# A change to a kernel

A Trainium2 kernel in raw Bass. Each change is traced through the code before it is run; then its result is given, and at the end why.

## The inputs

From the reference program:

~~~python
kernel_name = 'mk_gnn_preln_d4_gnn_r16_73e607'
~~~

The reference program's inputs, by name, type and shape:

~~~text
x: float32 [625, 512]
src: int32 [10625]
dst: int32 [10625]
edge_attr_64: float32 [10625, 64]
edge_type_2: int32 [10625]
L0_gnn_basis1: float32 [30, 512, 512]
L0_gnn_att1: float32 [2, 30]
L0_gnn_gate_w1: float32 [2, 512, 1]
L0_gnn_root1: float32 [512, 512]
L0_gnn_bias1: float32 [512]
L0_gnn_basis2: float32 [30, 512, 512]
L0_gnn_att2: float32 [2, 30]
L0_gnn_gate_w2: float32 [2, 512, 1]
L0_gnn_root2: float32 [512, 512]
L0_gnn_bias2: float32 [512]
L1_gnn_W_gcn: float32 [512, 512]
L1_gnn_b_gcn: float32 [512]
L1_gnn_W_dense: float32 [512, 512]
L1_gnn_b_dense: float32 [512]
L2_gnn_W1: float32 [1088, 512]
L2_gnn_b1: float32 [512]
L2_gnn_W2: float32 [512, 512]
L2_gnn_b2: float32 [512]
L2_gnn_W3: float32 [1024, 512]
L2_gnn_b3: float32 [512]
L2_gnn_W4: float32 [512, 512]
L2_gnn_b4: float32 [512]
L2_gnn_gamma: float32 [512]
L2_gnn_beta: float32 [512]
L3_gnn_W: float32 [512, 1024]
L3_gnn_b: float32 [512]
~~~

## The kernel

This version passes the check below. Parts that the changes do not touch are left out, as marked.

~~~python
import itertools
from contextlib import ExitStack
import numpy as np
import concourse.bass as bass
from concourse import mybir
F32 = mybir.dt.float32
F32R = mybir.dt.float32r
BF16 = mybir.dt.bfloat16
FP16 = mybir.dt.float16
I32 = mybir.dt.int32
ALU = mybir.AluOpType
ACT = mybir.ActivationFunctionType
AX_X = mybir.AxisListType.X
P = 128
N = 625
E = 10625
D = 512
ED = 64
NB = 30
NT = -(-N // P)
NP = NT * P
KT = D // P
ET = -(-E // P)
HALF = NP // 2
SUB = 28
# ... lines 26 to 28 left out
CLAMP = 1e9
NG = NT + 1
NS = ET + NT - 2
# ... lines 32 to 38 stand in the diff
def gnn_stack(nc, a, out):
    ctx = ExitStack()
    with ctx:
        def sb(name, shape, dt, where=ctx):
            return where.enter_context(nc.sbuf_tensor(name, shape, dt))
        TURN = (2, 3)
        sems = {}
        def sem(name):
            if name not in sems:
                sems[name] = nc.alloc_semaphore(name)
            return sems[name]
# ... lines 50 to 52 left out
            nc.all_engine_barrier()
        def above_zero(v):
            return not isinstance(v, int) or v > 0
# ... lines 56 to 62 stand in the diff
        PS = ctx.enter_context(nc.psum_tensor("PS", [P, 8, 512], F32))
        x_rows = sb("x_rows", [P, NT, D], F32)
        h_rows = sb("h_rows", [P, NT, D], F32)
        hT = sb("hT", [P, KT, NP], F32)
        ident = sb("ident", [P, P], F32)
        slot_of_col = sb("slot_of_col", [P, P], F32)
        chunk_of = sb("chunk_of", [1, 2, SC], I32)
# ... lines 70 to 74 left out
        def newton_rsqrt(dve, name, n, v, r0, tmp, r):
            nc.vector.tensor_tensor(tmp, r0, r0, ALU.mult).then_inc(sem(name), 1)
            dve.wait_ge(sem(name), n + 1)
            nc.vector.tensor_tensor(r, tmp, v, ALU.mult).then_inc(sem(name), 1)
            dve.wait_ge(sem(name), n + 2)
            nc.vector.tensor_scalar(tmp, r, -0.5, 1.5, ALU.mult, ALU.add).then_inc(sem(name), 1)
            dve.wait_ge(sem(name), n + 3)
            nc.vector.tensor_tensor(r, r0, tmp, ALU.mult).then_inc(sem(name), 1)
# ... lines 83 to 86 left out
        def norm_stats_dve(dve, q, src, ready=None):
            for c in range(NT):
                if ready:
                    dve.wait_ge(sem(ready), c + 1)
                nc.vector.bn_stats(stats[:, c, :], src[:, c, :]).then_inc(sem("norm_bn"), 1)
            for c in range(NT):
                dve.wait_ge(sem("norm_bn"), 2 * NT * q + c + 1)
                nc.vector.bn_aggr(moments[:, c, :], stats[:, c, :]).then_inc(sem("norm_bn"), 1)
            dve.wait_ge(sem("norm_bn"), 2 * NT * (q + 1))
            nc.vector.tensor_scalar(var_eps, moments[:, :, 1], EPS, None, ALU.add).then_inc(sem("norm_var"), 1)
        def norm_act(act, q):
            act.wait_ge(sem("norm_var"), q + 1)
            nc.scalar.activation(ln_var, var_eps, ACT.Ln).then_inc(sem("norm_ln"), 1)
            act.wait_ge(sem("norm_ln"), q + 1)
            nc.scalar.activation(rs0, ln_var, ACT.Exp, scale=-0.5).then_inc(sem("norm_est"), 1)
        def norm_rows_dve(dve, q, src, dst, relu=None):
            dve.wait_ge(sem("norm_est"), q + 1)
            newton_rsqrt(dve, "norm_newton", 4 * q, var_eps, rs0, rtmp, rstd)
            for c in range(NT):
                nc.vector.tensor_scalar(dst[:, c, :], src[:, c, :], moments[:, c, 0:1], rstd[:, c:c + 1],
                                        ALU.subtract, ALU.mult).then_inc(sem("norm_rows"), 1)
            if relu:
                for c in range(NT):
                    dve.wait_ge(sem("norm_rows"), NT * q + c + 1)
                    nc.vector.tensor_scalar(dst[:, c, :], dst[:, c, :], 0.0, None, ALU.max).then_inc(sem(relu), 1)
# ... lines 112 to 124 left out
        def rows_pe(pe, tag, terms, banks):
            for c in range(NT):
                if above_zero(c + 1 - len(banks)):
                    pe.wait_ge(sem(tag + "_ev"), c + 1 - len(banks))
                for n, (l, r) in enumerate(terms):
# ... lines 130 to 132 left out
        rec5_src = sb("rec5_src", [P, ET, 2], F32)
        slot_row = sb("slot_row", [P, 2, ET], I32)
        counts_rec = sb("counts_rec", [P, 2 * NT * NP], F32)
# ... lines 136 to 142 stand in the diff
            w_rel = [sb(f"w_rel{l}", [P, 2, KT, D], F32, early) for l in range(2)]
            ring1 = sb("ring1", [P, RING1, 4 * D], F32, early)
            ring2 = sb("ring2", [P, RING2, LOW * D], F32, early)
            y_more = sb("y_more", [P, 2, D], F32, early)
            stage = sb("stage", [P, STAGE, D], F32, early)
            root = sb("root", [P, KT, D], F32, early)
# ... lines 149 to 156 stand in the diff
            ends = sb("ends", [P, 2, ET], F32, early)
            kind = sb("kind", [P, ET], F32, early)
            att_col = [sb(f"att_col{l}", [QROWS, 2], F32, early) for l in range(2)]
            quarter = sb("quarter", [QROWS, 4], F32, early)
            mixer = [sb(f"mixer{l}", [QROWS, 32], F32, early) for l in range(2)]
            att2 = sb("att2", [P, 2 * NB], F32, early)
            gate_cols = sb("gate_cols", [P, KT, 4], F32, early)
            bgcn_col = sb("bgcn_col", [P, KT], F32, early)
            rec3_src = sb("rec3_src", [P, SUB, REC], F32, early)
            place = sb("place", [P, 2, ET], F32, early)
# ... lines 167 to 169 left out
            earlier = sb("earlier", [P, P], BF16, early)
            earlier_tile = sb("earlier_tile", [P, ET + 1], BF16, early)
            one_col = sb("one_col", [P, 1], BF16, early)
            sort_space = w_rel[1][:].rearrange("p r k o -> p (r k o)")
            sort_at = list(itertools.accumulate([0, NG * P, NG * ET, NG * (ET + 1), 2 * ET, 2 * ET, 2 * ET, 2 * SC, 2 * NG, 2 * NG, 2 * NG, NG, 2 * ET, 4 * SC, SC // 8, D // 2]))
# ... lines 175 to 178 left out
            group, slot, slot_tile = (part(j).rearrange("p (d t) -> p d t", d=2) for j in (3, 4, 5))
            chunk_f = part(6).rearrange("p (d t) -> p d t", d=2)
            tiles_of, first_tile, first_slot = (part(j).rearrange("p (d k) -> p d k", d=2) for j in (7, 8, 9))
            group_id = part(10)
            values = part(11).rearrange("p (j t) -> p j t", j=2)
            by_chunk = part(12).rearrange("p (j t) -> p j t", j=4)
# ... lines 185 to 191 stand in the diff
            def y(r, c):
                n = 2 * c + r
                return y_more[:, n, :] if n < 2 else ring1[:, 3 - (n - 2) // 4, (n - 2) % 4 * D:((n - 2) % 4 + 1) * D]
            bias1, bias2, bdense_row, b1_row = (rows_in[:, j, :] for j in range(4))
            deg, ln_deg, dinv0, dtmp, dinv = (small2[:, j, :] for j in range(5))
            SIDE, SORT_BANK, MOVE_BANK = 7, 5, 6
# ... lines 198 to 220 stand in the diff
            def _(pe):
                def solo(name):
                    if side:
                        pe.wait_ge(sem("side_ev"), len(side))
                    side[name] = len(side)
                    return SIDE
                def turn(name, alone):
                    n = len(side)
                    pe.wait_ge(sem("side_ev"), max(n - 2, alone))
# ... lines 230 to 237 stand in the diff
                        pe.wait_ge(sem("packing"), NT * g)
                        pe.wait_ge(sem("packed"), NT * g)
# ... lines 240 to 251 stand in the diff
                                     start=False, stop=False, skip_group_check=True).then_inc(sem("hot_used"), 1)
                def tile_sums():
                    pe.wait_ge(sem("in_group"), 3)
# ... lines 255 to 266 left out
                def mix(n, bank):
                    pe.wait_ge(sem(f"basis_in{slot_of[n]}"), 16 * times[n] + 16)
                    for c in range(4):
                        m = nc.tensor.matmul(PS[32 * c:32 * c + 32, bank, :], mixer[n // COLS1][:], ring1[0:QROWS, slot_of[n], c * D:(c + 1) * D],
                                             start=True, stop=True)
                    m.then_inc(sem("side_mm"), 1)
# ... lines 273 to 311 left out
                for e in range(ET):
# ... lines 313 to 316 left out
                    if e in T0_AT:
# ... lines 318 to 320 left out
                        turn_rows(c, solo(("T0", c)))
                    if e == G0_AT:
                        pe.wait_ge(sem("gate_in"), 16)
                        gates(0, range(NT), solo("G0"))
                    if e in R0_SORT:
                        c = R0_SORT.index(e)
                        pe.wait_ge(sem("root_in"), 16)
                        product(c, root, solo(("R0", c))).then_inc(sem("side_mm"), 1)
                pe.wait_ge(sem("words"), 1)
                for t in range(NS):
# ... lines 331 to 335 left out
                    if t in MIX_COUNT:
                        n = SORT_MIXED + MIX_COUNT.index(t)
                        mix(n, solo(piece(n)))
# ... lines 339 to 345 stand in the diff
                        pe.wait_ge(sem("packed"), 3 * NT)
                    product(c, w_rel[0][:, r, :, :], solo(("Y0", r, c)) if n < 2 else turn(("Y0", r, c), alone)).then_inc(sem("side_mm"), 1)
# ... lines 348 to 354 stand in the diff
                for c in range(NT):
                    gathered(c, 0)
                    if c:
                        pe.wait_ge(sem("h1"), c)
                        turn_rows(c - 1, turn(("T1", c - 1), alone))
                for c in range(NT):
                    if c == 1:
                        pe.wait_ge(sem("h1"), NT)
                        turn_rows(NT - 1, turn(("T1", NT - 1), alone))
                    pe.wait_ge(sem("side_ev"), side["T1", c] + 1)
                    gates(1, (c,), turn(("G1", c), alone))
                    if c == 0:
                        pe.wait_ge(sem("w_rel2_in"), 32)
                        pe.wait_ge(sem("summed2"), 2 * NB)
                    for r in range(2):
                        product(c, w_rel[1][:, r, :, :], turn(("Y1", r, c), alone)).then_inc(sem("side_mm"), 1)
# ... lines 371 to 373 left out
                pe.wait_ge(sem("side_ev"), side["Y1", 1, NT - 1] + 1)
# ... lines 375 to 399 left out
                pe.wait_ge(sem("side_ev"), side["both", KT - 1] + 1)
                for c in range(NT):
                    pe.wait_ge(sem("side_ev"), side["T2", c] + 1)
                    product(c, w_both, turn(("YL", c), alone)).then_inc(sem("side_mm"), 1)
                pe.wait_ge(sem("adj"), NT)
                for c in range(NT):
                    pe.wait_ge(sem("x1"), c + 1)
                    for s in range(NT):
                        if c == 0:
                            pe.wait_ge(sem("side_ev"), side["YL", s] + 1)
# ... lines 410 to 415 left out
                for c in range(NT):
                    pe.wait_ge(sem("side_ev"), side["T3", c] + 1)
                    product(c, w_ij[0], turn(("tab0", c), alone)).then_inc(sem("side_mm"), 1)
# ... lines 419 to 424 left out
            def _(sp):
                w_of = lambda name: a[name].rearrange("(k p) o -> p k o", p=P)
                def load(n):
                    if last_in[n] is not None:
                        sp.wait_ge(sem("side_mm"), side[piece(last_in[n])] + 1)
                    src = a["basis1_rows"][n] if n < COLS1 else a["basis2_rows"][n - COLS1]
                    sp.dma_start(ring1[0:QROWS, slot_of[n], :], src).then_inc(sem(f"basis_in{slot_of[n]}"), 16)
                def store(n):
                    scratch, cols, j = (w1_dram, COLS1, n) if n < COLS1 else (w2_dram, COLS2, n - COLS1)
                    sp.wait_ge(sem("side_ev"), side[piece(n + 1)] + 1)
                    for c in range(4):
                        sp.dma_start(scratch[:, cols * c + j:cols * c + j + 2, :],
                                     stage[32 * c:32 * c + 8, n % STAGE:n % STAGE + 2, :]).then_inc(sem(f"w_out{n // 2 % (STAGE // 2)}"), 16)
                def load_low(b):
                    if b >= RING2:
                        sp.wait_ge(sem("summed2"), 2 * (b - RING2) + 2)
                    else:
                        sp.wait_ge(sem("pad_out"), 48)
                    sp.dma_start(ring2[:, b % RING2, :], a["basis2_low"][b]).then_inc(sem(f"low_in{b % RING2}"), 16)
                sp.dma_start(idx[:], a["edge_ends"]).then_inc(sem("idx_in"), 16)
                sp.dma_start(node_of_col[:], a["in_node_of_col"].broadcast_to((P, NP))).then_inc(sem("cols_in"), 16)
# ... lines 446 to 450 left out
                sp.dma_start(slot_of_col[:], a["in_slot_of_col"].broadcast_to((P, P))).then_inc(sem("slots_in"), 16)
# ... lines 452 to 454 left out
                sp.dma_start(x_rows[:, 0:NT - 1, :], a["in_x"][0:(NT - 1) * P, :]
                             .rearrange("(c p) f -> p c f", p=P)).then_inc(sem("x_in"), 16)
                sp.wait_ge(sem("x_zero"), 1)
                sp.dma_start(x_rows[0:N - (NT - 1) * P, NT - 1, :], a["in_x"][(NT - 1) * P:N, :]).then_inc(sem("x_in"), 16)
# ... lines 459 to 462 left out
                for n in range(RING1, COLS1 + COLS2):
                    load(n)
                    if n == W1_BEFORE:
                        for h in range(STAGE // 2):
                            sp.wait_ge(sem(f"w_out{h}"), 64 * pairs_of(h, COLS1))
                        sp.dma_start(w_rel[0][:].rearrange("p r k o -> p (r k) o"),
                                     w1_dram.rearrange("q p o -> p q o")).then_inc(sem("w_rel1_in"), 16)
                    if n % 2:
                        store(n - 5)
                    if n == 6:
# ... lines 473 to 491 stand in the diff
                sp.dma_start(root[:], w_of("L0_gnn_root2")).then_inc(sem("root_in"), 16)
                sp.wait_ge(sem("side_mm"), side["Y0", 1, NT - 1] + 1)
                for r in range(2):
                    sp.dma_start(w_ij[r], a["L2_gnn_W1"][r * D:(r + 1) * D, :]
                                 .rearrange("(k p) o -> p k o", p=P)).then_inc(sem("w_ij_in"), 16)
                sp.wait_ge(sem("summed2"), 2 * NB)
                sp.dma_start(w_gcnT, a["w_gcnT"].rearrange("(k p) o -> p k o", p=P)).then_inc(sem("dense_in"), 16)
                sp.dma_start(w_dense, w_of("L1_gnn_W_dense")).then_inc(sem("dense_in"), 16)
# ... lines 500 to 503 left out
                for c in range(NT):
                    sp.wait_ge(sem("side_ev"), side["tab0", c] + 1)
# ... lines 506 to 510 left out
            def _(pool):
# ... lines 512 to 517 left out
                nc.gpsimd.memset(x_rows[:, NT - 1, :], 0.0).then_inc(sem("x_zero"), 1)
                nc.gpsimd.memset(blank, 0.0).then_inc(sem("blank"), 1)
                pool.wait_ge(sem("blank"), 1)
                for h in range(2):
# ... lines 522 to 532 stand in the diff
                    if p < 2:
                        pool.wait_ge(sem("sorted1"), 16 * SUB * (p + 1))
                        pool.dma_start(rec3_src[:], a["edge_rec"][:, part_of(p + 1), :]).then_inc(sem(f"rec3_in{p + 1}"), 16)
# ... lines 536 to 538 left out
            def _(dve):
                def move_hots(e):
                    if e >= HOT:
# ... lines 542 to 562 stand in the diff
                                            ALU.is_equal).then_inc(sem("one_hot"), 1)
                    nc.vector.tensor_scalar(is_src[:, t % HOT, :], node_of_col[:], by_chunk[:, 2, t:t + 1], by_chunk[:, 3, t:t + 1],
                                            ALU.is_equal, ALU.mult).then_inc(sem("one_hot"), 1)
                def groups():
# ... lines 567 to 571 left out
                    nc.vector.tensor_scalar(group, ends[:], 1.0 / P, -255.0 / 512, ALU.mult, ALU.add).then_inc(sem("group"), 1)
                    dve.wait_ge(sem("group"), 1)
                    nc.vector.tensor_scalar(group, group, ROUND, -ROUND, ALU.add, ALU.add).then_inc(sem("group"), 1)
                    dve.wait_ge(sem("group"), 2)
                    dve.wait_ge(sem("group_id"), 1)
                    dve.wait_ge(sem("in_group"), 1)
                    for d in range(2):
                        nc.vector.tensor_tensor(in_group[:, d, :, 0:ET], group[:, d, :].unsqueeze(1).broadcast_to((P, NG, ET)),
# ... lines 580 to 586 stand in the diff
                def records():
                    nc.vector.tensor_copy(rec5_src[:, :, 0].bitcast(I32), idx[:, :, 1]).then_inc(sem("rec_set"), 1)
                    nc.vector.tensor_scalar(rec5_src[:, :, 1], place[:, 0, :], 1.0, None, ALU.add).then_inc(sem("rec_set"), 1)
                    dve.wait_ge(sem("rec3_in0"), 16)
                    nc.vector.tensor_scalar(rec3_src[:, :, 2], place[:, 1, part_of(0)], 1.0, None, ALU.add).then_inc(sem("rec_set"), 1)
                def pack_chunks():
                    digit = chunk_f[:, 1, :].rearrange("p (j i) -> p j i", i=8)
                    dve.wait_ge(sem("chunk_f"), 4)
                    for i in range(7, -1, -1):
                        if i == 7:
                            nc.vector.tensor_copy(words_f, digit[:, :, i]).then_inc(sem("word_step"), 1)
                        else:
# ... lines 599 to 607 stand in the diff
                                          PS[0:ET, SORT_BANK, 0:2 * NG].unsqueeze(2).broadcast_to((ET, 2 * NG, P))).then_inc(sem("per_tile"), 1)
                    dve.wait_ge(sem("first_tile"), 1)
                    nc.vector.memset(first_tile[:, :, NG - 1], float(NS)).then_inc(sem("first_tile"), 1)
                def slots(d):
                    n, k, v = tiles_of[:, d, :], slot[:, d, :], slot_tile[:, d, :]
                    rank = PS[:, SORT_BANK, 0:NG * (ET + 1)].rearrange("p (k t) -> p k t", k=NG)
                    dve.wait_ge(sem("ranked"), 2 - d)
                    step = sem(f"slot_step{d}")
                    nc.vector.tensor_scalar(n, rank[:, :, ET], 1.0 / P, (P - 1) / P - 255.0 / 512, ALU.mult, ALU.add).then_inc(step, 1)
                    dve.wait_ge(step, 1)
                    nc.vector.tensor_scalar(n, n, ROUND, -ROUND, ALU.add, ALU.add).then_inc(step, 1)
                    dve.wait_ge(step, 2)
                    for j in range(1, NT):
                        nc.vector.tensor_tensor(first_tile[:, d, j:j + 1], first_tile[:, d, j - 1:j], tiles_of[:, d, j - 1:j],
                                                ALU.add).then_inc(step, 1)
                        dve.wait_ge(step, 2 + j)
                    dve.wait_ge(sem("first_tile"), 2)
                    nc.vector.tensor_scalar(first_slot[:, d, :], first_tile[:, d, :], float(P), None, ALU.mult).then_inc(step, 1)
                    dve.wait_ge(step, 7)
                    nc.vector.tensor_tensor(ranks, rank[:, :, 0:ET], first_slot[:, d, :].unsqueeze(2).broadcast_to((P, NG, ET)),
                                            ALU.add).then_inc(sem("rank_read"), 1)
                    dve.wait_ge(sem("rank_read"), 2 - d)
                    nc.vector.tensor_tensor(ranks, ranks, in_group[:, d, :, 0:ET], ALU.mult).then_inc(step, 1)
                    dve.wait_ge(step, 8)
                    nc.vector.tensor_reduce(k, ranks.rearrange("p k t -> p t k"), AX_X, ALU.add).then_inc(step, 1)
                    dve.wait_ge(step, 9)
                    nc.vector.tensor_scalar(v, k, 1.0 / P, -255.0 / 512, ALU.mult, ALU.add).then_inc(step, 1)
                    dve.wait_ge(step, 10)
                    nc.vector.tensor_scalar(v, v, ROUND, -ROUND, ALU.add, ALU.add).then_inc(step, 1)
                    dve.wait_ge(step, 11)
                    nc.vector.scalar_tensor_tensor(k, v, -float(P), k, ALU.mult, ALU.add).then_inc(step, 1)
                    dve.wait_ge(step, 12)
                    nc.vector.scalar_tensor_tensor(ranks[:, 0, :], k, float(SC), v, ALU.mult, ALU.add).then_inc(step, 1)
                    dve.wait_ge(step, 13)
                    nc.vector.tensor_copy(slot_row[:, d, :], ranks[:, 0, :]).then_inc(sem(f"slot_row{d}"), 1)
                def chunks(d):
                    f = chunk_f[:, d, :]
                    for j in range(1, NT):
                        if j == 1:
                            nc.vector.tensor_scalar(f, slot_of_col[:, 0:SC], first_tile[:, d, j:j + 1], None, ALU.is_gt).then_inc(sem("chunk_f"), 1)
                        else:
                            dve.wait_ge(sem("chunk_f"), 4 * (1 - d) + j - 1)
                            nc.vector.scalar_tensor_tensor(f, slot_of_col[:, 0:SC], first_tile[:, d, j:j + 1], f,
                                                           ALU.is_gt, ALU.add).then_inc(sem("chunk_f"), 1)
                    dve.wait_ge(sem("chunk_f"), 4 * (2 - d))
                    nc.vector.tensor_copy(chunk_of[0:1, d, :], f[0:1, :]).then_inc(sem("chunk_of"), 1)
                def unpack(g, c):
# ... lines 655 to 659 left out
                    nc.vector.tensor_scalar(w, v, 1.0 / PACK, -(PART * P / 2) / PACK, ALU.mult, ALU.add).then_inc(sem("ones_part"), 1)
# ... lines 661 to 663 left out
                    if g == 0:
                        nc.vector.scalar_tensor_tensor(counts[0][:, c, :], w, -PACK, v, ALU.mult, ALU.add).then_inc(sem("counts"), 1)
                    else:
                        dve.wait_ge(sem("counts"), n - NT + 1)
                        nc.vector.tensor_tensor(counts[1][:, c, :], counts[1][:, c, :], w, ALU.add).then_inc(sem("ones_read"), 1)
                        nc.vector.scalar_tensor_tensor(v, w, -PACK, v, ALU.mult, ALU.add).then_inc(sem("ones_read"), 1)
                        dve.wait_ge(sem("ones_read"), 2 * (n - NT) + 2)
                        nc.vector.tensor_tensor(counts[0][:, c, :], counts[0][:, c, :], v, ALU.add).then_inc(sem("counts"), 1)
                def sum2(n):
                    b, r = n // 2, n % 2
                    dve.wait_ge(sem(f"low_in{b % RING2}"), 16 * (b // RING2) + 16)
                    w = w_rel[1][:, r, 0:LOW, :].rearrange("p k o -> p (k o)")
                    scale = att2[:, r * NB + b:r * NB + b + 1]
                    if b == 0:
                        nc.vector.tensor_scalar(w, ring2[:, b % RING2, :], scale, None, ALU.mult).then_inc(sem("summed2"), 1)
                    else:
                        dve.wait_ge(sem("summed2"), n - 1)
                        nc.vector.scalar_tensor_tensor(w, ring2[:, b % RING2, :], scale, w, ALU.mult, ALU.add).then_inc(sem("summed2"), 1)
                def gate(name, n, cols):
                    dve.wait_ge(sem("side_ev"), side[name] + 1)
# ... lines 684 to 686 left out
                def norm_chunk(q, c):
                    s = NT * q + c
                    nc.vector.bn_stats(stats[:, c, :], x_rows[:, c, :]).then_inc(sem("chunk_bn"), 1)
# ... lines 690 to 695 left out
                    nc.vector.tensor_scalar(h_rows[:, c, :], x_rows[:, c, :], moments[:, c, 0:1], rstd[:, c:c + 1],
                                            ALU.subtract, ALU.mult).then_inc(sem("chunk_rows"), 1)
                dve.wait_ge(sem("idx_in"), 16)
                nc.vector.tensor_copy(ends[:, 0, :], idx[:, :, 0]).then_inc(sem("keys"), 1)
                nc.vector.tensor_copy(ends[:, 1, :], idx[:, :, 1]).then_inc(sem("keys"), 1)
                dve.wait_ge(sem("type_in"), 16)
                nc.vector.tensor_copy(kind[:], etype).then_inc(sem("keys"), 1)
                dve.wait_ge(sem("keys"), 3)
                nc.vector.tensor_scalar(kind[:], kind[:], 0.0, None, ALU.not_equal).then_inc(sem("keys"), 1)
# ... lines 705 to 710 left out
                for l in range(2):
                    for r in range(2):
                        nc.vector.tensor_scalar(mixer[l][:, 4 * r:4 * r + 4], quarter[:], att_col[l][:, r:r + 1], None,
                                                ALU.mult).then_inc(sem("mixer"), 1)
                nc.vector.memset(two[:], 2.0).then_inc(sem("two"), 1)
                nc.vector.memset(none, 0.0).then_inc(sem("zeros"), 1)
# ... lines 717 to 735 stand in the diff
                    for c in range(NT):
                        if t == PART + 5 + 2 * c:
# ... lines 738 to 747 stand in the diff
                for c in range(NT):
                    dve.wait_ge(sem("side_ev"), side["R0", c] + 1)
                    nc.vector.tensor_tensor(h_rows[:, c, :], h_rows[:, c, :], bias1, ALU.add).then_inc(sem("r0_bias"), 1)
                done = 0
                for c in range(NT):
                    for n in range(done, done + SUM2_BEFORE_H1[c]):
                        sum2(n)
                    done += SUM2_BEFORE_H1[c]
                    dve.wait_ge(sem("r0_bias"), c + 1)
                    dve.wait_ge(sem("o0_mm"), c + 1)
# ... lines 758 to 764 stand in the diff
                        for m in range(NT):
                            nc.vector.tensor_tensor(x_rows[:, m, :], x_rows[:, m, :], bias2, ALU.add).then_inc(sem("xb"), 1)
                nc.vector.tensor_tensor(all_edges[:], counts[0], counts[1], ALU.add).then_inc(sem("all_edges"), 1)
# ... lines 768 to 770 left out
                dve.wait_ge(sem("w_rel2_in"), 32)
                for k in range(KT):
                    nc.vector.tensor_scalar(bgcn_rep[:, k, :], slot_of_col[:], 0.0, bgcn_col[:, k:k + 1], ALU.mult,
# ... lines 774 to 778 left out
                for c in range(NT):
                    dve.wait_ge(sem("o1_mm"), c + 1)
                    dve.wait_ge(sem("xb"), c + 1)
                    nc.vector.tensor_tensor(x_rows[:, c, :], x_rows[:, c, :], PS[:, c, :], ALU.add).then_inc(sem("x1"), 1)
                    dve.wait_ge(sem("x1"), c + 1)
                    norm_chunk(0, c)
                for s in range(NT):
                    dve.wait_ge(sem("side_ev"), side["adj", (NT + 1) * s // 4] + 1)
                    own = adj[:, s, s * P:(s + 1) * P]
                    nc.vector.tensor_tensor(own, own, ident[:], ALU.add).then_inc(sem("adj"), 1)
                dve.wait_ge(sem("side_ev"), side["shift"] + 1)
                nc.vector.tensor_tensor(shift_row, shift_row, bdense_row, ALU.add).then_inc(sem("shift"), 1)
                dve.wait_ge(sem("shift"), 1)
                for c in range(NT):
                    dve.wait_ge(sem("chunk_rows"), c + 1)
                    nc.vector.tensor_tensor(x_rows[:, c, :], x_rows[:, c, :], shift_row, ALU.add).then_inc(sem("xs"), 1)
                for c in range(NT):
                    dve.wait_ge(sem("xs"), c + 1)
                    dve.wait_ge(sem("oL_mm"), c + 1)
                    if c == 0:
                        dve.wait_ge(sem("side_mm"), side["T2", NT - 1] + 1)
                    nc.vector.scalar_tensor_tensor(x_rows[:, c, :], PS[:, c, :], dinv[:, c:c + 1], x_rows[:, c, :],
                                                   ALU.mult, ALU.add).then_inc(sem("x2"), 1)
# ... lines 802 to 806 left out
                for c in range(NT):
                    dve.wait_ge(sem("side_mm"), side["T3", c] + 1)
                    nc.vector.tensor_scalar(h_rows[:, c, :], h_rows[:, c, :], 0.0, None, ALU.max).then_inc(sem("h3"), 1)
            @block.scalar
            def _(act):
                alone = side["Y0", 1, 0] + 1
# ... lines 813 to 816 left out
                def keep_stage(name, s):
                    bank = turned(name)
                    if s >= STAGE:
                        act.wait_ge(sem(f"w_out{s // 2 % (STAGE // 2)}"), 64 * (s // STAGE))
                    nc.scalar.copy(stage[:, s % STAGE, :], PS[:, bank, :]).then_inc(sem("side_ev"), 1)
                def pack(g):
                    act.wait_ge(sem("hot_used"), ET + PART * (g + 1))
# ... lines 824 to 828 left out
                    for c in range(NT):
                        bank, at = TAIL_OF(c)
                        nc.scalar.copy(packed[:, c, 512:NP], PS[:, bank, at:at + TAIL]).then_inc(sem("packed"), 1)
# ... lines 832 to 848 left out
                    nc.scalar.activation(ln_var[:, c:c + 1], var_eps[:, c:c + 1], ACT.Ln).then_inc(sem("chunk_ln"), 1)
                    act.wait_ge(sem("chunk_ln"), s + 1)
                    nc.scalar.activation(rs0[:, c:c + 1], ln_var[:, c:c + 1], ACT.Exp, scale=-0.5).then_inc(sem("chunk_est"), 1)
# ... lines 852 to 859 stand in the diff
                    if e in T0_AT:
                        c = T0_AT.index(e)
                        keep_turned(("T0", c), c, True)
                    if e == G0_AT:
                        gate_exp("G0", slice(0, 2 * NT))
                    if e in R0_SORT:
                        c = R0_SORT.index(e)
                        keep_product(("R0", c), h_rows[:, c, :])
                for t in range(NS):
                    if t % PART == PART - 1:
                        pack(t // PART)
                    if t in MIX_COUNT:
                        n = SORT_MIXED + MIX_COUNT.index(t)
                        keep_stage(piece(n), n)
                    if t in R0_COUNT:
                        c = len(R0_SORT) + R0_COUNT.index(t)
                        keep_product(("R0", c), h_rows[:, c, :])
                act.wait_ge(sem("gate"), 1)
                for n, (r, c) in enumerate(Y0):
                    keep_product(("Y0", r, c), y(r, c), gate_e[:, 2 * c + r:2 * c + r + 1])
# ... lines 880 to 931 left out
        with p3:
# ... lines 933 to 955 left out
            def _(sp):
# ... lines 957 to 966 left out
                sp.dma_start(rows_in2[:], a["in_rows_in2"].broadcast_to((P, 4 * D)).rearrange("p (r o) -> p r o", r=4)).then_inc(sem("rows2_in"), 16)
# ... lines 968 to 1008 left out
            def _(dve):
# ... lines 1010 to 1019 left out
                def grown(l, t):
# ... lines 1021 to 1024 left out
                    nc.vector.scalar_tensor_tensor(u, u, 2.0, u, ALU.add, ALU.mult).then_inc(sem(f"top{l}"), 1)
# ... lines 1026 to 1031 left out
                def one_hot(t):
# ... lines 1033 to 1171 left out
        with p45:
# ... lines 1173 to 1218 left out
            def _(dve):
# ... lines 1220 to 1272 left out
                def one_hot(t):
# ... lines 1274 to 1380 left out
            def _(pe):
# ... lines 1382 to 1422 left out
                def turn(j):
                    pe.wait_ge(sem("is_src5"), TURN_GROUP * (j + 1))
                    if j:
                        pe.wait_ge(sem("is_srcT"), j)
                    for g in range(TURN_GROUP):
                        m = nc.tensor.transpose(PS[:, TURN_BANK, g * P:(g + 1) * P], is_src5[:, (TURN_GROUP * j + g) % HOT5, :], ident[:])
                    m.then_inc(sem("turned"), 1)
# ... lines 1430 to 1477 left out
                chunks = {}
# ... lines 1479 to 1493 left out
def lay_out(inputs):
    g = {n: np.asarray(v) for n, v in inputs.items()}
    f32 = np.float32
    ends = np.full((ET * P, 2), NP, np.int32)
    ends[:E, 0], ends[:E, 1] = g["src"], g["dst"]
    kind = np.zeros((ET * P,), np.int32)
# ... lines 1500 to 1546 left out
~~~

## The check

Each version is built for the chip and then run in the instruction-level simulator with its race detector on. The run must end, and the outputs must be finite and agree with the reference within bounds. A version can fail by a data race, a semaphore race, a deadlock, NaN or inf, wrong values, a read of memory that it has not written, or a refusal by the build. The simulator fills memory that was never written with NaN and refuses most reads of bytes that still belong to an earlier tile.

## Change 1, to the kernel above

~~~diff
--- before.py
+++ after.py
@@ -32,7 +32,8 @@
 SC = NS + 1
 REC = 4 + ED
 ROUND = 12582912.0
-LOW = 2
+KIND = 1024.0
+LOW = 1
 PART = NS // 3
 assert ET == 3 * SUB and NS == 3 * PART and PART * P < PACK and (PACK + 1) * PART * P < 2**24 and NB * 4 <= QROWS
 TAIL = NP - 512
@@ -56,7 +57,7 @@
         def dram(name, shape, dt=F32):
             return nc.dram_tensor(name, shape, dt, kind="Internal").ap()
         w1_dram = dram("w1_scratch", (8, P, D))
-        w2_dram = dram("w2_scratch", (8, P // 2, D))
+        w2_dram = dram("w2_scratch", (8, (KT - LOW) * P // 4, D))
         tables = [[dram(f"table_{l}_{s}", (NP, D)) for s in "ij"] for l in (2, 3)]
         rec3_dram = dram("rec3_scratch", (P * SC, REC))
         rec5_dram = dram("rec5_scratch", (P * SC, 2))
@@ -136,7 +137,7 @@
         rec = counts_rec[:, 0:SC * REC].rearrange("p (t w) -> p t w", t=SC)
         early = ctx.enter_context(ExitStack())
         with early:
-            RING1, RING2, COLS1, COLS2, STAGE, HOT = 4, 4, 32, 16, 6, 6
+            RING1, RING2, COLS1, COLS2, STAGE, HOT = 4, 8, 32, 24, 6, 6
             part_of = lambda p: slice(SUB * p, SUB * (p + 1))
             pairs_of = lambda h, cols: len(range(h, cols // 2, STAGE // 2))
             counts = [counts_rec[:, NT * NP * r:NT * NP * (r + 1)].rearrange("p (c n) -> p c n", c=NT) for r in range(2)]
@@ -149,8 +150,8 @@
             rows_in = sb("rows_in", [P, 4, D], F32, early)
             packed = sb("packed", [P, NT, NP], F32, early)
             ones_part = sb("ones_part", [P, NP], F32, early)
-            is_slot = sb("is_slot", [P, HOT, P], BF16, early)
-            is_src = sb("is_src", [P, HOT, NP], BF16, early)
+            is_slot = sb("is_slot", [P, HOT, P], FP16, early)
+            is_src = sb("is_src", [P, HOT, NP], FP16, early)
             words = sb("words", [1, SC // 8], I32, early)
             node_of_col = sb("node_of_col", [P, NP], FP16, early)
             idx = sb("idx", [P, ET, 2], I32, early)
@@ -185,7 +186,7 @@
             words_f, none = part(13), part(14).bitcast(BF16)
             blank = ring2[:].rearrange("p b o -> p (b o)")[:, 0:SC // 2 * REC]
             adj = ring1[:, 0:2, :].rearrange("p b o -> p (b o)")[:, 0:NT * NP].rearrange("p (c n) -> p c n", c=NT)
-            w_gcnT, w_dense = (ring2[:, 2 * j:2 * j + 2, :].rearrange("p b (k o) -> p (b k) o", o=D) for j in range(2))
+            w_gcnT, w_dense = (ring2[:, 4 * j:4 * j + 4, :] for j in range(2))
             all_edges = packed
             w_both = packed[:].rearrange("p c n -> p (c n)")[:, 0:KT * D].rearrange("p (k o) -> p k o", k=KT)
             w_ij = [w_rel[0][:, r, :, :] for r in range(2)]
@@ -198,23 +199,21 @@
             TAIL_OF = lambda c: (5, c * TAIL) if c < 4 else (6, 0)
             tails = PS[:, 5:7, :].rearrange("p b (u o) -> p (b u) o", o=TAIL)
             NCOLS = COLS1 + COLS2
-            MIX_FIRST, MIX_SORT, MIX_COUNT = 6, range(2, ET, 7), range(1, NS, 4)
+            MIX_FIRST, MIX_SORT, MIX_COUNT = 6, range(2, ET, 6), tuple(t - (t == 57) for t in range(1, NS, 4))
             SORT_MIXED = MIX_FIRST + len(MIX_SORT)
             COUNT_MIXED = SORT_MIXED + len(MIX_COUNT)
-            T0_AT, G0_AT, R0_SORT, R0_COUNT = range(12, 37, 6), 44, (52, 66), (18, 40, 62)
-            FREE_AFTER = COUNT_MIXED + 1
-            slot_of = [n % RING1 if n < FREE_AFTER else (n - FREE_AFTER + 1) % 3 for n in range(NCOLS)]
+            T0_AT, G0_AT, R0_SORT, R0_COUNT = range(36, 61, 6), 66, (73, 82), (10, 28, 57)
+            Y0 = [(r, c) for c in range(NT) for r in range(2)]
+            LATE = (1, 1, 2, 2, 2, 2, 1, 1, 1, 1)
+            late_at = [COUNT_MIXED + sum(LATE[:n]) for n in range(len(Y0) + 1)]
+            LATE_MIX = {n: range(late_at[n], late_at[n + 1]) for n in range(len(Y0))}
+            slot_of = [n % 4 if n < late_at[2] else (n - late_at[2]) % 3 if n < late_at[6] else (n - late_at[6]) % 2 for n in range(NCOLS)]
             times = [slot_of[:n].count(slot_of[n]) for n in range(NCOLS)]
             last_in = [max((m for m in range(n) if slot_of[m] == slot_of[n]), default=None) for n in range(NCOLS)]
-            LATE_MIX = {1: (COUNT_MIXED,), 2: (COUNT_MIXED + 1,), 3: (COUNT_MIXED + 2,), 4: (COUNT_MIXED + 3,),
-                        5: (COUNT_MIXED + 4, COUNT_MIXED + 5), 6: (COUNT_MIXED + 6,), 7: (COUNT_MIXED + 7,)}
-            W1_BEFORE = 37
-            Y0 = [(r, c) for c in range(NT) for r in range(2)]
+            W1_BEFORE, LOW_FROM = 37, 40
             piece = lambda n: ("mix1", n) if n < COLS1 else ("mix2", n - COLS1)
-            SUM2_BEFORE_H1 = (38, 6, 6, 6, 4)
-            assert COUNT_MIXED + 8 == NCOLS and COLS1 < W1_BEFORE and sum(SUM2_BEFORE_H1) <= 2 * NB
-            assert max(n for n in range(NCOLS) if slot_of[n] == 3) < COUNT_MIXED
-            assert max(n for n in range(NCOLS) if slot_of[n] == 2) <= COUNT_MIXED + 5
+            SUM2_BEFORE_H1 = (16, 11, 11, 11, 11)
+            assert late_at[-1] == NCOLS and COLS1 < W1_BEFORE and sum(SUM2_BEFORE_H1) <= 2 * NB
             side = {}
             block = early.enter_context(nc.Block())
             @block.tensor
@@ -230,8 +229,8 @@
                     side[name] = n
                     return 5 + n % 3
                 def sort(e):
-                    pe.wait_ge(sem("one_hot"), 4 * e + 4)
-                    nc.tensor.matmul(PS[:, MOVE_BANK, 0:3 * SC], is_slot[:, e % HOT, :], is_src[:, e % HOT, 0:3 * SC],
+                    pe.wait_ge(sem("one_hot"), 3 * e + 3)
+                    nc.tensor.matmul(PS[:, MOVE_BANK, 0:2 * SC], is_slot[:, e % HOT, :], is_src[:, e % HOT, 0:2 * SC],
                                      start=(e == 0), stop=(e == ET - 1), skip_group_check=True).then_inc(sem("hot_used"), 1)
                 def clear(g):
                     if g:
@@ -240,12 +239,12 @@
                     else:
                         pe.wait_ge(sem("zeros"), 1)
                         pe.wait_ge(sem("rank_read"), 2)
-                        pe.wait_ge(sem("by_chunk"), 5)
+                        pe.wait_ge(sem("by_chunk"), 4)
                     for bank in range(7):
                         nc.tensor.matmul(PS[:, bank, 0:512 if bank < 6 else TAIL], none[:, 0:P], none[:, 0:512 if bank < 6 else TAIL],
                                          start=True, stop=False, skip_group_check=True)
                 def count(t, c):
-                    pe.wait_ge(sem("one_hot"), 4 * ET + 2 * t + 2)
+                    pe.wait_ge(sem("one_hot"), 3 * ET + 2 * t + 2)
                     nc.tensor.matmul(PS[:, bass.ds(c, 1), :].rearrange("p c o -> p (c o)"), is_slot[:, t % HOT, :], is_src[:, t % HOT, 0:512],
                                      start=False, stop=False, skip_group_check=True)
                     nc.tensor.matmul(tails[:, bass.ds(c, 1), :].rearrange("p c o -> p (c o)"), is_slot[:, t % HOT, :], is_src[:, t % HOT, 512:NP],
@@ -339,7 +338,7 @@
                     if t in R0_COUNT:
                         c = len(R0_SORT) + R0_COUNT.index(t)
                         product(c, root, solo(("R0", c))).then_inc(sem("side_mm"), 1)
-                alone = len(side) + 2
+                alone = len(side) + 2 + LATE[0]
                 pe.wait_ge(sem("w_rel1_in"), 16)
                 for n, (r, c) in enumerate(Y0):
                     if n == 2:
@@ -348,7 +347,7 @@
                     for m in LATE_MIX.get(n, ()):
                         if n == 1:
                             pe.wait_ge(sem("packed"), 3 * NT)
-                        mix(m, turn(piece(m), alone))
+                        mix(m, turn(piece(m), alone) if n else solo(piece(m)))
                 for c in range(NT):
                     pe.wait_ge(sem("packing"), 2 * NT + c + 1)
                 pe.wait_ge(sem("side_ev"), side["Y0", 1, NT - 1] + 1)
@@ -473,19 +472,20 @@
                         sp.dma_start(rec3_src[:], a["edge_rec"][:, part_of(0), :]).then_inc(sem("rec3_in0"), 16)
                     if n == 9:
                         sp.dma_start(root[:], w_of("L0_gnn_root1")).then_inc(sem("root_in"), 16)
+                    if 0 <= n - LOW_FROM < RING2:
+                        load_low(n - LOW_FROM)
                     if n == 20:
+                        sp.dma_start(rows_in[:], a["in_rows_in"].broadcast_to((P, 4 * D)).rearrange("p (r o) -> p r o", r=4)).then_inc(sem("rows_in"), 16)
                         sp.dma_start(att2[:], a["att2_row"].broadcast_to((P, 2 * NB))).then_inc(sem("att2_in"), 16)
                         sp.dma_start(bgcn_col[:], a["in_bgcn_col"]).then_inc(sem("bgcn_in"), 16)
                 for n in (COLS1 + COLS2 - 4, COLS1 + COLS2 - 2):
                     store(n)
-                sp.dma_start(rows_in[:], a["in_rows_in"].broadcast_to((P, 4 * D)).rearrange("p (r o) -> p r o", r=4)).then_inc(sem("rows_in"), 16)
-                for b in range(RING2):
-                    load_low(b)
                 for h in range(STAGE // 2):
                     sp.wait_ge(sem(f"w_out{h}"), 64 * pairs_of(h, COLS1 + COLS2))
                 sp.wait_ge(sem("chunk_of"), 2)
+                sp.wait_ge(sem("hot_used"), ET + NS)
                 for r in range(2):
-                    sp.dma_start(w_rel[1][:, r, LOW:KT, :], w2_dram[4 * r:4 * r + 4].rearrange("(k h) c o -> (h c) k o", h=2)).then_inc(sem("w_rel2_in"), 16)
+                    sp.dma_start(w_rel[1][:, r, LOW:KT, :], w2_dram[4 * r:4 * r + 4].rearrange("q c o -> (q c) o").rearrange("(k p) o -> p k o", p=P)).then_inc(sem("w_rel2_in"), 16)
                 for b in range(RING2, NB):
                     load_low(b)
                 sp.wait_ge(sem("side_mm"), side["R0", NT - 1] + 1)
@@ -522,11 +522,15 @@
                     pool.dma_start(rec3_dram.rearrange("(p t) w -> p (t w)", p=P)[:, h * SC // 2 * REC:(h + 1) * SC // 2 * REC],
                                    blank).then_inc(sem("pad_out"), 16)
                 pool.dma_start(rec5_dram.rearrange("(p t) w -> p (t w)", p=P), blank[:, 0:2 * SC]).then_inc(sem("pad_out"), 16)
+                def slots_of_part(p):
+                    pool.wait_ge(sem(f"rec3_in{p}"), 16)
+                    nc.gpsimd.tensor_scalar(rec3_src[:, :, 2], place[:, 1, part_of(p)], 1.0, None, ALU.add).then_inc(sem("rec_set"), 1)
                 pool.wait_ge(sem("pad_out"), 48)
                 pool.wait_ge(sem("rec_set"), 3)
                 pool.wait_ge(sem("slot_row1"), 1)
                 for p in range(3):
                     if p:
+                        slots_of_part(p)
                         pool.wait_ge(sem("rec_set"), 3 + p)
                     for t in range(SUB):
                         scatter(SUB * p + t, rec3_src[:, t, :])
@@ -542,21 +546,19 @@
                         dve.wait_ge(sem("hot_used"), e - HOT + 1)
                     nc.vector.tensor_scalar(is_slot[:, e % HOT, :], node_of_col[:, 0:P], slot[:, 1, e:e + 1], None,
                                             ALU.is_equal).then_inc(sem("one_hot"), 1)
-                    for j, value in enumerate((values[:, 0, :], values[:, 1, :], place[:, 0, :])):
+                    for j, value in enumerate((values[:, 0, :], values[:, 1, :])):
                         nc.vector.tensor_scalar(is_src[:, e % HOT, SC * j:SC * (j + 1)], node_of_col[:, 0:SC], slot_tile[:, 1, e:e + 1],
                                                 value[:, e:e + 1], ALU.is_equal, ALU.mult).then_inc(sem("one_hot"), 1)
                 def read_moved():
-                    moved = PS[:, MOVE_BANK, 0:3 * SC].rearrange("p (j t) -> p j t", j=3)
+                    moved = PS[:, MOVE_BANK, 0:2 * SC].rearrange("p (j t) -> p j t", j=2)
                     dst_s, kind_s, src_s, weight_s = (by_chunk[:, j, :] for j in range(4))
                     dve.wait_ge(sem("hot_used"), ET)
+                    nc.vector.tensor_scalar(kind_s, moved[:, 1, :], KIND, None, ALU.is_ge).then_inc(sem("by_chunk"), 1)
                     nc.vector.tensor_scalar(dst_s, moved[:, 0, :], -1.0, None, ALU.add).then_inc(sem("by_chunk"), 1)
-                    nc.vector.tensor_scalar(kind_s, moved[:, 1, :], 8.0, None, ALU.is_ge).then_inc(sem("by_chunk"), 1)
                     dve.wait_ge(sem("by_chunk"), 2)
-                    nc.vector.scalar_tensor_tensor(src_s, kind_s, -8.0, moved[:, 1, :], ALU.mult, ALU.add).then_inc(sem("by_chunk"), 1)
+                    nc.vector.scalar_tensor_tensor(src_s, kind_s, -KIND, moved[:, 1, :], ALU.mult, ALU.add).then_inc(sem("by_chunk"), 1)
                     nc.vector.tensor_scalar(weight_s, kind_s, PACK - 1.0, 1.0, ALU.mult, ALU.add).then_inc(sem("by_chunk"), 1)
-                    dve.wait_ge(sem("by_chunk"), 3)
-                    nc.vector.scalar_tensor_tensor(src_s, src_s, float(P), moved[:, 2, :], ALU.mult, ALU.add).then_inc(sem("by_chunk"), 1)
-                    dve.wait_ge(sem("by_chunk"), 5)
+                    dve.wait_ge(sem("by_chunk"), 4)
                 def count_hots(t):
                     dve.wait_ge(sem("hot_used"), ET + t - HOT + 1)
                     nc.vector.tensor_scalar(is_slot[:, t % HOT, :], node_of_col[:, 0:P], by_chunk[:, 0, t:t + 1], None,
@@ -580,7 +582,7 @@
                                                 group_id.unsqueeze(2).broadcast_to((P, NG, ET)), ALU.is_equal).then_inc(sem("in_group"), 1)
                 def places():
                     nc.vector.scalar_tensor_tensor(place[:], group, -float(P), ends[:], ALU.mult, ALU.add).then_inc(sem("place"), 1)
-                    nc.vector.scalar_tensor_tensor(values[:, 1, :], kind[:], 8.0, group[:, 0, :], ALU.mult, ALU.add).then_inc(sem("place"), 1)
+                    nc.vector.scalar_tensor_tensor(values[:, 1, :], kind[:], KIND, ends[:, 0, :], ALU.mult, ALU.add).then_inc(sem("place"), 1)
                     dve.wait_ge(sem("place"), 2)
                     nc.vector.tensor_scalar(values[:, 0, :], place[:, 1, :], 1.0, None, ALU.add).then_inc(sem("values"), 1)
                     dve.wait_ge(sem("values"), 1)
@@ -599,9 +601,6 @@
                             nc.vector.scalar_tensor_tensor(words_f, words_f, 8.0, digit[:, :, i], ALU.mult, ALU.add).then_inc(sem("word_step"), 1)
                         dve.wait_ge(sem("word_step"), 8 - i)
                     nc.vector.tensor_copy(words[:], words_f[0:1, :]).then_inc(sem("words"), 1)
-                def later_records(p):
-                    dve.wait_ge(sem(f"rec3_in{p}"), 16)
-                    nc.vector.tensor_scalar(rec3_src[:, :, 2], place[:, 1, part_of(p)], 1.0, None, ALU.add).then_inc(sem("rec_set"), 1)
                 def tile_counts():
                     dve.wait_ge(sem("tile_sums"), 1)
                     nc.vector.tensor_copy(per_tile[0:ET].rearrange("t d k p -> t (d k) p"),
@@ -717,19 +716,25 @@
                 tile_counts()
                 places()
                 slots(1)
-                dve.wait_ge(sem("x_in"), 32)
-                norm_stats_dve(dve, 0, x_rows)
-                chunks(1)
-                pack_chunks()
-                slots(0)
-                norm_rows_dve(dve, 0, x_rows, h_rows)
                 dve.wait_ge(sem("cols_in"), 16)
                 for e in range(ET):
                     move_hots(e)
-                    if e == 60:
+                    if e == 20:
+                        dve.wait_ge(sem("x_in"), 32)
+                        norm_stats_dve(dve, 0, x_rows)
+                    if e == 26:
+                        norm_rows_dve(dve, 0, x_rows, h_rows)
+                    if e == 40:
+                        slots(0)
+                    if e == 50:
+                        chunks(1)
+                    if e == 56:
+                        pack_chunks()
+                    if e == 64:
+                        records()
+                    if e == 76:
                         gate("G0", 1, slice(0, 2 * NT))
-                    if e == 66:
-                        records()
+                        chunks(0)
                 read_moved()
                 for t in range(NS):
                     count_hots(t)
@@ -738,10 +743,8 @@
                             unpack(0, c)
                         if t == 2 * PART + 5 + 2 * c:
                             unpack(1, c)
-                chunks(0)
                 for c in range(NT):
                     unpack(2, c)
-                later_records(1)
                 dve.wait_ge(sem("att2_in"), 16)
                 dve.wait_ge(sem("chunk_of"), 2)
                 dve.wait_ge(sem("rows_in"), 16)
@@ -758,7 +761,6 @@
                     nc.vector.tensor_tensor(h_rows[:, c, :], h_rows[:, c, :], PS[:, c, :], ALU.add).then_inc(sem("h1"), 1)
                 for n in range(done, 2 * NB):
                     sum2(n)
-                later_records(2)
                 for c in range(NT):
                     gate(("G1", c), c + 2, slice(2 * c, 2 * c + 2))
                     if c == 0:
@@ -852,8 +854,9 @@
                 act.preload_act_table_set("natural_log_exp_and_others")
                 for n in range(MIX_FIRST):
                     keep_stage(piece(n), n)
-                norm_act(act, 0)
                 for e in range(ET):
+                    if e == 22:
+                        norm_act(act, 0)
                     if e in MIX_SORT:
                         n = MIX_FIRST + MIX_SORT.index(e)
                         keep_stage(piece(n), n)
~~~

### Trace

1. Hunks in order.
- Constants: `KIND = 1024.0` is new and LOW goes 2→1. `w2_dram` becomes (8, 96, 512), from 3*128/4.
- RING2 4→8, COLS2 16→24. `is_slot` and `is_src` become FP16. `w_gcnT` and `w_dense` become direct slices of `ring2`.
- The mix schedule, `slot_of`, LATE and the R0/T0/G0 places change.
- `sort` moves two value columns instead of three, so `one_hot` rises 3 per tile and `by_chunk` ends at 4. `alone` grows by LATE[0], and mix 42 runs on a solo bank.
- SP: `rows_in` and the first eight `load_low` move earlier, a `hot_used` wait is added, and `w2` is read differently.
- Pool takes over the slot column of record parts 1 and 2.
- DVE: norm, `slots(0)`, `chunks` and `pack_chunks` move inside the sort loop, and `records` goes from e == 66 to e == 64. ACT: `norm_act` moves to e == 22.

2. Constants: NT=5, NP=640, ET=84, NG=6, NS=87, SC=88, PART=29. Ring2 per partition was 4*1024 floats and is 8*512 now, the same 16 KiB. `blank` takes 44*68=2992 floats of 4096. `w_gcnT` is [P,4,512], which fits its (k p) source. The FP16 tiles keep the BF16 size.

3. Is FP16 exact? Sorted values are dst place+1 ≤ 128 and kind*1024+src. The padding src is 640, so no value exceeds 1664 < 2048, which is exact. In the count phase the weight is PACK. The assert needs 3712 < PACK and (PACK+1)*3712 < 2^24, so PACK lies below 4519. `PACK - 1.0` plus 1 restores it. PACK's own line is left out; 4096, the power of two in that window, is exact in FP16 and far from overflow. The old BF16 tile had fewer mantissa bits, so a PACK it held exactly is also held by FP16 here.

4. Decoding: `kind_s` = moved ≥ 1024, and an untyped src is at most 640. `src_s` = moved − 1024*kind gives 0..640. Padding edges go to tile 87, since `first_tile` of the last group is set to NS, and counting stops at 86. An empty slot gives dst −1, which matches no column. Increments are kind 1, dst 2, wait 2, src 3, weight 4, wait 4; `clear(0)` waits 4. Each instruction has at most one PSUM operand. The values are right.

5. `one_hot`: `move_hots` raises 1+2=3. PE waits 3 at e=0, 123 at e=40 and 252 at e=83; count t=0 waits 254, and DVE has reached 254 by then. The numbers agree.

6. Mix counts. MIX_SORT is 2..80 step 6, 14 entries, so SORT_MIXED=20. MIX_COUNT has 22 entries (57 becomes 56), so COUNT_MIXED=42. LATE sums to 14, giving 56=NCOLS. `late_at` = 42,43,44,46,48,50,52,53,54,55,56. T0 is at 36..60, G0 at 66, R0 at 73 and 82; none coincides with a mix, and neither do 10, 28, 57.

7. R0 at t=28 and 57 now meets `pack`. ACT runs `pack(0)` first, waiting `hot_used` 84+29. PE's visible order puts R0 after the left-out lines 331-335, which hold the count. Even if R0 is issued, its `solo` waits only for an eviction that precedes the pack (mix at t=25). Bank 7 is outside the packed banks 0..6. There is no cycle.

8. Ring1 against y. Y0 n=2..5 writes slot 3 and n=6..9 slot 2. The last mix with slot 3 is 43, issued after Y0 n=1 and before Y0 n=2. Mixes 44..51 use slots 0,1,2,0,1,2,0,1; the last of slot 2 is 49, at n=4, before Y0 n=6. Mixes 52..55 use 0,1,0,1. ACT evicts after the product's `side_mm`, and PE completes matmuls in program order, as the Trainium skill's TensorE page states. No later load hits slots 2 or 3. Each load waits for the mix of `last_in`, so `basis_in` has one DMA outstanding per slot.

9. Banks: solos are Y0[0], mix 42, Y0[1], so `alone` = len+3. ACT's `side["Y0", 1, 0] + 1` is also len+3. Both sides choose the same banks. Mix 43, the first turn, waits `packed` 15. ACT's late mix loop is in the left-out lines.

10. Stage and stores: `keep_stage(n)` waits for the store of pair n−6, issued at SP index n−1 for even n. SP's `load(n-1)` there needs at worst mix n−3, and earlier evictions free it. At n=37 stores 0..30 are out, counts 6,5,5 times 64. The tail adds stores 52 and 54 to the loop's 50, 28 pairs in all: 10,9,9. Columns are 24*3+22+2=96, the width of `w2_dram`. The read `(q c)` gives 384 rows as 3*128, row q*96+c; the old form was row q*64+c, so the row rule is the same. `lay_out`'s use of LOW is left out.

11. Does the w_rel2 DMA overwrite sort data? It now writes floats 512..2047 and 2560..4095. By the accumulate list, `slot` is 1950..2118, `values` 2504..2672, `by_chunk` 2672..3024, `words_f` from 3024 and `none` 3035..3291. `by_chunk` is read until `count_hots(86)`. The new `sp.wait_ge(sem("hot_used"), ET + NS)` is 171, which needs the last count and so the last `one_hot`. DVE is strict FIFO, so the older reads are over; the last clear on PE is too. `sum2` writes 0..511 and 2048..2559 from DVE, after all DVE readers, whose reads DVE's waits on `hot_used` cover; the PE reads of part 0 precede `ranked`. Ordered.

12. DVE order. After e=20, `norm_stats_dve` waits `x_in`, which depends only on Pool's `x_zero`. ACT at e=22 has passed mix 9 (e=20), whose sort needs `move_hots(20)`, already issued. DVE at e=26 waits `norm_est`; PE T0 is first at 36. `slots(0)` at 40 waits `ranked` 2, and PE needs only `rank_read` 1 from `slots(1)` for reuse; its exact lines are left out. `clear(0)` waits `rank_read` 2, given at 40. It reads bank 5 while sort writes bank 6.

13. `chunks(1)` at 50 raises `chunk_f` to 4 and `pack_chunks` at 56 waits 4. `chunks(0)` at 76 waits 5,6,7,8 after `slots(0)`. `words` comes before PE's wait. G0 at DVE e=76 needs PE and ACT at e=66, whose hots exist. `records` at 64 needs `rec3_in0`, issued at SP n=6. No cycle.

14. R0 writes `h_rows[:, 0]` at 73: the T0 reads are earlier in PE order, and `side_mm` covers them.

15. Pool: `rec_set` is 3 from DVE, then Pool makes 4 and waits 4, then 5. `place` was written before `rec_set` 3. Both operands are SBUF FP32, legal for GpSimd, and the completion wait precedes the scatter's reads. Part p+1 is loaded after `sorted1`, so the older scatters are over.

16. Low ring: b=0..7 wait `pad_out` 48, all three blank DMAs. `load_low(8)` waits `summed2` 2 and b=29 waits 44. DVE's sums before each h1 reach 16, 27, 38, 49, 60. The first 16 need only b ≤ 7, and the 44th comes before h1 of c=3, which needs `gathered(3,0)`, issued after h1 of c=2. SP does not depend on h1 of c=3 there; root2 is needed later. No deadlock. `rows_in` has its own buffer and semaphore.

17. Weighing: every traced place closes. The riskiest access is the wider w_rel[1] DMA over `by_chunk` and `slot`, closed by `sp.wait_ge(sem("hot_used"), ET + NS)`. What remains is in left-out lines, mainly `lay_out` and ACT's late loop. The forecast is a pass.

Verdict before the run: it passes the check (chance of passing: 83 in 100).

### Result

The version passed the check. It also gave the right result on a Trainium2 chip.

## Why change 1 passed

A near version deadlocked:

~~~text
DeadlockException: Deadlock detected!
simulate(): machine quiescent with 5 timeline(s) still parked — deadlock:
  Core 0: PE waits for ACT, ACT waits for PE.
  Core 0: PE is stuck at I-2527 (EventSemaphore, just before kernel.py:269): side_ev (Sem106) is 54 and must be >= 55. ACT I-5479 (TensorCopy, kernel.py:823) would add 1, but comes 1 instruction after I-5478, where ACT is stuck; 74 more instructions would add to it.
  Core 0: ACT is stuck at I-5478 (EventSemaphore, just before kernel.py:823): side_mm (Sem102) is 54 and must be >= 55. PE I-2531 (Matmult, kernel.py:269) would add 1, but comes 4 instructions after I-2527, where PE is stuck; 74 more instructions would add to it.
[cut]
~~~

From that version to this one:

~~~diff
--- before.py
+++ after.py
@@ -339,5 +339,5 @@
                         c = len(R0_SORT) + R0_COUNT.index(t)
                         product(c, root, solo(("R0", c))).then_inc(sem("side_mm"), 1)
-                alone = len(side) + 2
+                alone = len(side) + 2 + LATE[0]
                 pe.wait_ge(sem("w_rel1_in"), 16)
                 for n, (r, c) in enumerate(Y0):
@@ -348,5 +348,5 @@
                         if n == 1:
                             pe.wait_ge(sem("packed"), 3 * NT)
-                        mix(m, turn(piece(m), alone))
+                        mix(m, turn(piece(m), alone) if n else solo(piece(m)))
                 for c in range(NT):
                     pe.wait_ge(sem("packing"), 2 * NT + c + 1)
~~~

The likeliest break was the hand-over on PE from single-bank `solo` evictions to rotating `turn` banks. Before Y0, `side` holds 42 mixes + 5 T0 + G0 + 5 R0 = 53 names. Y0's first product is index 53, mix 42 is 54, and Y0's second product is 55.

The near version had `alone` = 55 and sent mix 42 through `turn`. Its wait was max(54-2, 55) = 55, but only 54 evictions can precede it. The 55th is the copy of mix 42 itself. The message shows this: PE has `side_ev` 54 and needs 55, while ACT has `side_mm` 54 and needs 55.

Here mix 42 takes `solo`, which waits 54, and Y0's second product waits 55. With `alone = len(side) + 2 + LATE[0]` = 56, the first turn, mix 43 at index 56, waits 56, which the evictions of 0..55 supply. ACT's `side["Y0", 1, 0] + 1` is also 56. With `alone` left at 55, mix 43 (5 + 56 % 3 = bank 7) could start before bank 7's last eviction (not run).

The deciding rule comes from the code and the message: a wait before a piece may ask only for evictions of earlier pieces. The simulator and the chip both gave the right result.

The trace in hindsight. One step is false in a detail. Step 16 says that `gathered(3,0)` is issued after h1 of c=2. In the printed PE loop only `pe.wait_ge(sem("h1"), c)` at c=2 stands before it, so it follows h1 of c=0 and c=1. The conclusion holds, because the 44th sum still comes before h1 of c=3 on DVE and needs no later h1. Step 9 decided the case: it put mix 42 on `solo` and found `alone` equal to len+3 on both engines, 56. It stopped at bank agreement and never tested whether `max(n - 2, alone)` can be met. That is the condition the near version broke, so the real risk was only partly closed. Steps 7, 9, 10, 11 and 12 rested in part on left-out lines: PE's count order, ACT's late mixes, `lay_out`, the reads of part 0 and the `ranked` code. PACK's value in step 3 was also inferred. The pass on simulator and chip settles that none of these doubts broke the result.

To carry over. When pieces are inserted around a switch from waiting on every eviction to waiting on a floor such as `alone`, number the pieces and check that each wait asks for no more evictions than earlier pieces supply, yet enough to free the bank it reuses.
